# A change to a kernel

A Trainium2 kernel in raw Bass. Each change is traced through the code before it is run; then its result is given, and at the end why.

## The inputs

From the reference program:

~~~python
kernel_name = 'mk_metaformer_d1_conv_nhwc128_2e5e94'
_drawn_inputs = setup_inputs
def setup_inputs(seed: int = 0):
    np.random.seed(seed)
    _w = jnp.asarray
    def _rec_inputs():
        import jax
        import jax.numpy as jnp
        _gk = jax.random.key(seed)
        x = -0.000125 + 0.9999 * jax.random.normal(jax.random.fold_in(_gk, 1), (16, 128, 128, 128), jnp.float32)
        return x
    x = _rec_inputs()
    def _L0_conv_setup():
        import jax, jax.numpy as jnp
        import numpy as np
        DIM = 128
        WS = 4
        NUM_HEADS = 4
        key = jax.random.key(seed)
        k1, k2, k3, k4 = jax.random.split(key, 4)
        x = jax.random.normal(k1, (16, 128, 128, DIM), dtype=jnp.float32)
        w_qkv = jax.random.normal(k2, (DIM, 3 * DIM), dtype=jnp.float32) * (1.0 / np.sqrt(DIM))
        w_proj = jax.random.normal(k3, (DIM, DIM), dtype=jnp.float32) * (1.0 / np.sqrt(DIM))
        b_proj = jax.random.normal(k4, (DIM,), dtype=jnp.float32) * 0.01
        return {'x': x, 'w_qkv': w_qkv, 'w_proj': w_proj, 'b_proj': b_proj}
    _L0_conv_all = _L0_conv_setup()
    _L0_conv_in = {k: v for k, v in _L0_conv_all.items() if k in ('w_qkv', 'w_proj', 'b_proj', )}
    del _L0_conv_all
    def _L0_ffn_setup():
        import jax, jax.numpy as jnp
        import numpy as np
        B, S, D, E, H, O, K = (512, 2048, 128, 64, 512, 128, 8)
        key = jax.random.key(seed)
        k0, k1, k2, k3 = jax.random.split(key, 4)
        x = jax.random.normal(k0, (B, S, D), dtype=jnp.float32)
        gate_w = jax.random.normal(k1, (E, D), dtype=jnp.float32) * (1.0 / np.sqrt(D))
        gate_b = jnp.zeros((E,), dtype=jnp.float32)
        weight1 = jax.random.uniform(k2, (E, D + 1, H), dtype=jnp.float32, minval=-1.0, maxval=1.0) * (1.0 / np.sqrt(D + 1))
        weight2 = jax.random.uniform(k3, (E, H + 1, O), dtype=jnp.float32, minval=-1.0, maxval=1.0) * (1.0 / np.sqrt(H + 1))
        return {'x': x, 'gate_w': gate_w, 'gate_b': gate_b, 'weight1': weight1, 'weight2': weight2}
    _L0_ffn_all = _L0_ffn_setup()
    _L0_ffn_in = {k: v for k, v in _L0_ffn_all.items() if k in ('gate_w', 'gate_b', 'weight1', 'weight2', )}
    del _L0_ffn_all
    return {
        "x": x,
        "L0_conv_w_qkv": _L0_conv_in["w_qkv"],
        "L0_conv_w_proj": _L0_conv_in["w_proj"],
        "L0_conv_b_proj": _L0_conv_in["b_proj"],
        "L0_ffn_gate_w": _L0_ffn_in["gate_w"],
        "L0_ffn_gate_b": _L0_ffn_in["gate_b"],
        "L0_ffn_weight1": _L0_ffn_in["weight1"],
        "L0_ffn_weight2": _L0_ffn_in["weight2"],
    }
def setup_inputs(seed=0):
    import zlib
    import numpy as np
    out = dict(_drawn_inputs(seed))
    spreads = {'L0_ffn_gate_b': (0.0, 0.1)}
    factors = {'L0_conv_b_proj': 5.889,
     'L0_ffn_gate_w': 8.0,
     'L0_ffn_weight1': 8.0,
     'L0_ffn_weight2': 8.0}
    for name, (base, spread) in spreads.items():
        noise = np.random.default_rng([zlib.crc32(name.encode()), seed]).standard_normal(out[name].shape)
        drawn = base * np.exp(spread * noise) if base else spread * noise
        out[name] = jnp.asarray(drawn.astype(out[name].dtype))
    for name, factor in factors.items():
        out[name] = (out[name] * factor).astype(out[name].dtype)
    return out
~~~

## The kernel

This version passes the check below. Parts that the changes do not touch are left out, as marked.

~~~python
from contextlib import ExitStack
import concourse.bass as bass
from concourse import mybir
F32 = mybir.dt.float32
BF16 = mybir.dt.bfloat16
U32 = mybir.dt.uint32
ALU = mybir.AluOpType
ACT = mybir.ActivationFunctionType
X = mybir.AxisListType.X
P = 128
MASKED = -1e30
XT, QKV, SC, SM, PT, PV, ADD, LN2, GATE = 1, 2, 3, 4, 5, 6, 7, 8, 9
def metaformer_layer(nc, x, w_qkv, w_proj, b_proj, gate_w, gate_b, weight1, weight2, out):
    B, HH, WW, C = x.shape
    E, _, HID = weight1.shape
    HEADS = 4
    HD = C // HEADS
    J = 4
    BT = P * J
    S = HH * WW
    NBLK = B * S // BT
    CH = 8
    NCH = NBLK // CH
    QCH = NCH // B
    G = BT // 32
    K8 = 8
    PAIRS = B // 2
    NE = E // 8
    RING = 16
    SCALE = float(HD) ** -0.5
    assert C == P and E == 64 and HID == 4 * P and BT == 4 * WW and NBLK == CH * NCH
    x_blk = x.rearrange("b h w c -> (b h w) c").rearrange("(n p j) c -> n p (j c)", p=P, j=J)
    out_rows = out.rearrange("b h w c -> (b h w) c")
    out_blk = out_rows.rearrange("(n p j) c -> n p (j c)", p=P, j=J)
    expert_dram = nc.dram_tensor("expert_rows", (B, E, C), F32, kind="Internal").ap()
    ctx = ExitStack()
    with ctx:
        def sb(name, shape, dt=F32):
            return ctx.enter_context(nc.sbuf_tensor(name, shape, dt))
        def sem(name):
            return ctx.enter_context(nc.semaphore(name))
        arena_a = sb("arena_a", [P, 8192])
        arena_b = sb("arena_b", [P, 8192])
        arena_c = sb("arena_c", [P, 4096])
        arena_d = sb("arena_d", [P, 2048])
        xin = [arena_d[:, 512 * i:512 * i + 512] for i in range(4)]
# ... lines 47 to 52 left out
        kT = [arena_b[:, 7168 + 512 * i:7680 + 512 * i] for i in range(2)]
        v = [arena_c[:, 512 * i:512 * i + 512] for i in range(4)]
        pr = [arena_c[:, 2048 + 512 * i:2560 + 512 * i] for i in range(2)]
        pT = [arena_c[:, 3072 + 512 * i:3584 + 512 * i] for i in range(2)]
        gathered = arena_a[:, :].rearrange("p (n c) -> p n c", c=C)
        wsel = arena_b[:, :].rearrange("p (b n) -> p b n", b=PAIRS)
        onehot = arena_c[:, :].rearrange("p (n m) -> p n m", m=64)
        oT = [sb(f"oT{i}", [P, 512]) for i in range(2)]
        tn = [sb(f"tn{i}", [P, 512]) for i in range(2)]
        tnT = [sb(f"tnT{i}", [P, 512]) for i in range(2)]
        logits = sb("logits", [P, CH * 256])
        early = sb("early", [P, 1024])
# ... lines 65 to 69 left out
        gb2 = sb("gb2", [P, 1])
        ident = sb("ident", [P, P])
        mask_q = sb("mask_q", [P, P], BF16)
        mask_k = sb("mask_k", [P, 512], BF16)
# ... lines 74 to 93 left out
        sums = sb("sums", [P, NCH])
        b1_in = sb("b1_in", [E, HID])
        b1T = sb("b1T", [P, J, E])
        b2_sb = sb("b2_sb", [P, C])
        w1r = sb("w1r", [P, RING, HID])
        w2r = sb("w2r", [P, RING, HID])
        bank = [ctx.enter_context(nc.psum_tensor(f"bank{i}", [P, 512], F32)) for i in range(8)]
        ps_x, ps_q, ps_k, ps_v, ps_s, ps_o, ps_y, ps_t = bank
# ... lines 102 to 154 left out
        chunk_summed = sem("chunk_summed")
        w1_loaded = [sem(f"w1_loaded{i}") for i in range(RING)]
        w2_loaded = [sem(f"w2_loaded{i}") for i in range(RING)]
        biases_loaded = sem("biases_loaded")
        def slots(eng, step):
            for n in range(2 * CH):
                step(n, n % CH, lambda k, n=n: 0 <= n - k < NBLK, None)
            with eng.Fori(0, NCH - 2) as c:
                for u in range(CH):
                    step(CH * c + (2 * CH + u), u, lambda k: True, c)
            for n in range(NBLK, NBLK + CH + 6):
                step(n, n % CH, lambda k, n=n: 0 <= n - k < NBLK, n // CH - 2)
        def wait_uses(eng, s, n, u, k, ring, per, more=0):
            b = n - k
            if isinstance(b, int):
                if b // ring + 1 + more > 0:
                    eng.wait_ge(s[b % ring], per * (b // ring + 1 + more))
            else:
                off = 2 * CH + u - k
                c8 = n - (2 * CH + u)
                eng.wait_ge(s[off % ring], c8 * (per // ring) + per * (off // ring + 1 + more))
        def after(eng, s, value):
            if not isinstance(value, int) or value > 0:
                eng.wait_ge(s, value)
        def grouped(ap):
            return ap.rearrange("p (a g w) -> p a g w", a=16, w=2)
        def windows(ap):
            return ap.rearrange("p (g a w) -> p a g w", a=16, w=2)
        main = nc.Block()
        with main as block:
            @block.sync
            def _(sp):
# ... lines 187 to 194 left out
                for b in range(2):
                    sp.dma_start(xin[b], x_blk[b]).then_inc(x_loaded[b], 16)
                sp.dma_start(b1_in[:, :], weight1[:, C, :]).then_inc(biases_loaded, 16)
                for h in range(2):
                    sp.dma_start(b2_sb[64 * h:64 * h + 64, :], weight2[:, HID, :]).then_inc(biases_loaded, 16)
                sp.wait_ge(zeroed, 5)
                def step(n, u, has, chunk):
# ... lines 202 to 226 left out
                with sp.Fori(0, NCH - 3) as c:
                    for u in range(CH):
                        step(CH * c + (2 * CH + u), u, lambda k: True, None)
                for n in range(NBLK - CH, NBLK + CH):
                    step(n, n % CH, lambda k, n=n: 0 <= n - k < NBLK, None)
                    e = n - (NBLK - CH)
                    sp.dma_start(w1r[:, e, :], weight1[e, 0:C, :]).then_inc(w1_loaded[e], 16)
                    sp.dma_start(w2r[:, e, :], weight2[e, 0:HID, :].rearrange("(p a) o -> p (a o)", a=J))\
                      .then_inc(w2_loaded[e], 16)
                for i in range(8):
                    sp.wait_ge(stored[i], 16 * (NBLK // 8))
            @block.gpsimd
            def _(pool):
                pool.memset(ident[:, :], 0.0).then_inc(ident_zero, 1)
                pool.memset(arena_a[:, 4096:8192], 0.0).then_inc(zeroed, 1)
                pool.memset(arena_b[:, 0:4096], 0.0).then_inc(zeroed, 1)
# ... lines 243 to 245 left out
                pool.wait_ge(ident_zero, 1)
                pool.affine_select(out=ident[:, :], in_=ident[:, :], compare_op=ALU.not_equal, fill=1.0,
                                   base=0, pattern=[[-1, P]], channel_multiplier=1).then_inc(consts_set, 1)
                pool.wait_ge(consts_set, 4)
# ... lines 250 to 293 left out
            def _(pe):
                pe.wait_ge(consts_set, 4)
                pe.wait_ge(consts_loaded, 96)
                pe.transpose(ps_t[:, 0:E], gw_in[:, :], ident[0:E, 0:E]).then_inc(gw_turned, 1)
                pe.wait_ge(gwT_ready, 1)
                pe.wait_ge(biases_loaded, 48)
                for a in range(J):
                    ins = pe.transpose(ps_x[:, E * a:E * a + E], b1_in[:, a::J], ident[0:E, 0:E])
                ins.then_inc(gw_turned, 1)
                pe.wait_ge(gwT_ready, 2)
                pe.wait_ge(zeroed, 5)
                def step(n, u, has, chunk):
                    if has(QKV):
                        i = (u - QKV) % 2
                        pe.wait_ge(xnT_ready, n - QKV + 1)
                        after(pe, kT_ready, n - QKV)
                        pe.matmul(ps_k[:, :], w_sb[:, C:2 * C], xnT[i][:, :], start=True, stop=True)\
                          .then_inc(k_done, 1)
                    if has(XT):
                        pe.wait_ge(xn_ready, n - XT + 1)
                        after(pe, xnT_ready, n - XT)
                        for j in range(J):
                            ins = pe.transpose(ps_x[:, P * j:P * j + P], xn[(u - XT) % 2][:, P * j:P * j + P],
                                               ident[:, :])
                        ins.then_inc(x_turned, 1)
                    if has(QKV):
                        i = (u - QKV) % 2
                        after(pe, qT_ready, n - QKV)
                        pe.matmul(ps_q[:, :], w_sb[:, 0:C], xnT[i][:, :], start=True, stop=True)\
                          .then_inc(q_done, 1)
                    if has(GATE):
                        pe.wait_ge(tn_ready, n - GATE + 1)
                        after(pe, l_ready, n - GATE)
                        for j in range(J):
                            ins = pe.transpose(ps_t[:, P * j:P * j + P], tn[(u - GATE) % 2][:, P * j:P * j + P],
                                               ident[:, :])
                        ins.then_inc(t_turned, 1)
                    if has(PV):
# ... lines 332 to 336 left out
                        for t in range(J):
                            for h in range(HEADS):
                                m = P * t + HD * h
                                ins = pe.matmul(ps_o[HD * h:HD * h + HD, P * t:P * t + P], vv[:, m:m + HD],
                                                pb[:, :, m:m + 32], start=True, stop=True)
                        ins.then_inc(pv_done, 1)
                    if has(QKV):
                        i = (u - QKV) % 2
                        after(pe, v_ready, n - QKV)
                        for t in range(J):
                            ins = pe.matmul(ps_v[:, P * t:P * t + P], xnT[i][:, P * t:P * t + P],
                                            w_sb[:, 2 * C:3 * C], start=True, stop=True)
                        ins.then_inc(v_done, 1)
                    if has(SC):
# ... lines 351 to 353 left out
                        after(pe, shifted, n - SC)
                        pe.matmul(ps_s[:, :], mask_q[:, :], mask_k[:, :], start=True, stop=False,
                                  skip_group_check=True)
                        kk = kbd[i].rearrange("p (h m) -> p h m", h=HEADS)
                        for t in range(J):
                            for g in range(4):
                                m = 32 * (4 * t + g)
                                ins = pe.matmul(ps_s[32 * g:32 * g + 32, P * t:P * t + P], qT[i][:, m:m + 32],
                                                kk[:, :, m:m + 32], start=False, stop=(t == 3),
                                                skip_group_check=True)
                        ins.then_inc(scored, 1)
                    if has(PV):
                        pe.wait_ge(oT_ready, n - PV + 1)
                        after(pe, t_ready, n - PV)
                        for j in range(J):
                            ins = pe.matmul(ps_y[:, P * j:P * j + P], oT[(u - PV) % 2][:, P * j:P * j + P],
                                            wp_sb[:, :], start=True, stop=True)
                        ins.then_inc(y_done, 1)
                    if has(GATE):
                        pe.wait_ge(tnT_ready, n - GATE + 1)
                        for hf in range(2):
                            ins = pe.matmul(ps_t[64 * hf:64 * hf + 64, 0:256], gwT[:, :],
                                            tnT[(u - GATE) % 2][:, 256 * hf:256 * hf + 256], start=True, stop=True)
                        ins.then_inc(gate_done, 1)
                slots(pe, step)
            @block.scalar
            def _(act):
                act.wait_ge(consts_set, 4)
                nc.scalar.activation(early[:, 0:1], ident[:, 0:1], ACT.Exp).then_inc(exp_primed, 1)
                act.wait_ge(exp_primed, 1)
                act.sem_inc(chunk_summed, 1)
                act.wait_ge(gw_turned, 1)
                nc.scalar.activation(gwT[:, :], ps_t[:, 0:E], ACT.Copy).then_inc(gwT_ready, 1)
                act.wait_ge(gw_turned, 2)
                nc.scalar.activation(b1T[:, :, :], ps_x[:, 0:J * E].rearrange("p (a e) -> p a e", a=J), ACT.Copy)\
                    .then_inc(gwT_ready, 1)
                act.wait_ge(gwT_ready, 2)
                def step(n, u, has, chunk):
# ... lines 392 to 401 left out
                    if has(QKV):
                        i = (u - QKV) % 2
                        act.wait_ge(k_done, n - QKV + 1)
                        if has(QKV + 2):
                            wait_uses(act, kbd_moved, n, u, QKV + 2, 2, 64)
                        nc.scalar.activation(kT[i], ps_k[:, :], ACT.Copy).then_inc(kT_ready, 1)
                    if has(XT):
                        act.wait_ge(x_turned, n - XT + 1)
                        if has(XT + 2):
                            act.wait_ge(v_done, n - XT - 2 + 1)
                        nc.scalar.activation(windows(xnT[(u - XT) % 2]), grouped(ps_x[:, :]), ACT.Copy)\
                            .then_inc(xnT_ready, 1)
                    if has(SM):
# ... lines 415 to 417 left out
                    if has(QKV):
                        i = (u - QKV) % 2
                        act.wait_ge(q_done, n - QKV + 1)
                        if has(QKV + 2):
                            act.wait_ge(scored, n - QKV - 2 + 1)
                        nc.scalar.activation(qT[i], ps_q[:, :], ACT.Copy).then_inc(qT_ready, 1)
                    if has(GATE):
                        act.wait_ge(t_turned, n - GATE + 1)
                        if has(GATE + 2):
                            act.wait_ge(gate_done, n - GATE - 2 + 1)
                        nc.scalar.activation(
                            tnT[(u - GATE) % 2][:, :].rearrange("c (f p a) -> c a f p", f=2, a=2),
                            ps_t[:, :].rearrange("c (a f p) -> c a f p", a=2, f=2), ACT.Copy).then_inc(tnT_ready, 1)
                    if has(PV):
                        act.wait_ge(pv_done, n - PV + 1)
                        if has(PV + 2):
                            act.wait_ge(y_done, n - PV - 2 + 1)
                        nc.scalar.activation(grouped(oT[(u - PV) % 2][:, :]), windows(ps_o[:, :]), ACT.Copy)\
                            .then_inc(oT_ready, 1)
                    if has(QKV):
                        act.wait_ge(v_done, n - QKV + 1)
                        if has(QKV + 4):
                            act.wait_ge(pv_done, n - QKV - 4 + 1)
                        nc.scalar.activation(v[(u - QKV) % 4], ps_v[:, :], ACT.Copy).then_inc(v_ready, 1)
                    if has(0):
                        i = u % 2
# ... lines 444 to 451 left out
                    if u == 7 and has(GATE + 6):
                        act.wait_ge(l_ready, n - GATE - 3 + 1)
                        if chunk is not None:
                            act.wait_ge(chunk_summed, chunk + 2)
                        nc.scalar.activation(logits[:, 0:1024], early[:, :], ACT.Copy).then_inc(early_copied, 1)
                    if u == 5 and chunk is not None:
                        act.wait_ge(negm_ready, chunk + 1)
# ... lines 459 to 554 left out
                            dve.wait_ge(tn_ready, n - LN2 - 2 + 1)
                        dve.scalar_tensor_tensor(out=nmr[i][:, lo:hi], in0=mean2[i][:, lo:hi], scalar=-0.5,
                                                 in1=rstd[i][:, lo:hi], op0=ALU.mult, op1=ALU.mult)\
                           .then_inc(nmr_ready, 1)
                    if u == 1 and chunk is not None:
                        dve.max(v8[:, :], logits[:, :]).then_inc(v8_ready, 1)
                    if u == 4 and chunk is not None:
                        dve.wait_ge(v8_ready, chunk + 1)
                        dve.wait_ge(chunk_summed, chunk + 1)
                        dve.tensor_scalar(negm[:, :], v8[:, 0:1], -1.0, None, ALU.mult).then_inc(negm_ready, 1)
                        dve.max_index(i8[:, :], v8[:, :], logits[:, :]).then_inc(i8_ready, 1)
                        dve.tensor_copy(vals[:, bass.ds(8 * chunk, 8)], v8[:, :])
                        dve.wait_ge(i8_ready, chunk + 1)
                        dve.tensor_scalar(toks[:, bass.ds(8 * chunk, 8)], i8[:, :], 2.0, half[:, 0:1],
                                          ALU.mult, ALU.add).then_inc(chunk_kept, 1)
                slots(dve, step)
        cand_v, cand_t = (arena_d[:, 512 * i:512 * i + 512].rearrange("p (b f m) -> p b f m", b=PAIRS, f=2)
                          for i in range(2))
        cand_s = sb("cand_s", [P, PAIRS, 2, 4])
        chunk_base = arena_b[:, 0:NCH * K8].rearrange("p (c k) -> p c k", k=K8)
        iota64 = sb("iota64", [P, 64])
        earlier = arena_d[:, 1024:2048]
        top_m = sb("top_m", [P, PAIRS])
        rel_m = sb("rel_m", [P, PAIRS, 8])
        den = sb("den", [P, PAIRS])
        rden = sb("rden", [P, PAIRS])
        top_v = sb("top_v", [P, PAIRS, K8])
        top_i = sb("top_i", [P, PAIRS, K8], U32)
        top_f = sb("top_f", [P, 64])
        top_p = sb("top_p", [P, 64])
        tokf = sb("tokf", [P, 64])
        toku = sb("toku", [P, 64], U32)
        twice = sb("twice", [P, 64])
        put_f = sb("put_f", [P, 64])
        put_u = sb("put_u", [P, 64], U32)
        g_raw = sb("g_raw", [P, 64, 6])
        g_mv = sb("g_mv", [P, 64, 2])
        g_var = sb("g_var", [P, 64])
        g_rstd = sb("g_rstd", [P, 64])
        g_coef = sb("g_coef", [P, 64])
        g_mean = sb("g_mean", [P, 64])
        g_off = sb("g_off", [P, PAIRS])
        TOKENS_AT = {1: (3,), 3: (4,), 5: (5,), 7: (6,)}
        STATS = (0, 1, 2), (3, 4, 5), (6, 7)
        pooled = tn[0], tn[1]
        pooledT = arena_c[:, 1024:2048].rearrange("p (b r e) -> p b r e", r=2, e=E)
        hid = oT
        tok_rows = logits[:, 0:1024], logits[:, 1024:2048]
        hits = early
        outs = [arena_c[:, 2048 + 512 * i:2560 + 512 * i].rearrange("p (a o) -> p a o", a=J) for i in range(2)]
        expert_out = arena_c[:, 0:1024].rearrange("p (b c) -> p b c", c=C)
        spare = sb("spare", [P, 1])
        tail_consts = sem("tail_consts")
        based = sem("based")
        cands_moved = sem("cands_moved")
        d_step = sem("d_step")
        m_shift = sem("m_shift")
        m_exp = sem("m_exp")
        v_shift = sem("v_shift")
        v_exp = sem("v_exp")
        toku_ready = sem("toku_ready")
        gathers_in = [sem(f"gathers_in{b}") for b in range(PAIRS)]
        h_copied = sem("h_copied")
        g_var_ready = sem("g_var_ready")
        g_rstd_ready = sem("g_rstd_ready")
        pooled_ready = sem("pooled_ready")
        pooled_turned = sem("pooled_turned")
        pooledT_ready = sem("pooledT_ready")
        h_done = sem("h_done")
        h_biased = sem("h_biased")
        h_ready = sem("h_ready")
        o_done = sem("o_done")
        o_copied = sem("o_copied")
        o_stored = [sem(f"o_stored{i}") for i in range(2)]
        eo_loaded = sem("eo_loaded")
        eo_ready = sem("eo_ready")
        tokr_done = sem("tokr_done")
        tokr_copied = sem("tokr_copied")
        tokr_used = sem("tokr_used")
        wsel_ready = sem("wsel_ready")
        put_ready = sem("put_ready")
        rows_done = sem("rows_done")
        rows_added = sem("rows_added")
        rows_put = sem("rows_put")
        ps_h, ps_e, ps_r, ps_w = bank[0:2], bank[2:4], bank[4:6], bank[6:8]
        cv64 = cand_v[:, :, :, :].rearrange("p b f m -> p b (f m)")
        ct64 = cand_t[:, :, :, :].rearrange("p b f m -> p b (f m)")
        cs8 = cand_s[:, :, :, :].rearrange("p b f q -> p b (f q)")
        cm8 = cand_v[:, :, :, :].rearrange("p b f (q k) -> p b (f q) k", k=K8)[:, :, :, 0]
        with nc.Block() as block:
            @block.sync
            def _(sp):
                sp.wait_ge(based, 1)
                for par in range(2):
                    for hf in range(2):
                        d, s = slice(64 * par, 64 * par + 64), slice(64 * hf, 64 * hf + 64)
                        sp.dma_start(cand_v[d, :, hf, :],
                                     vals[s, :].rearrange("p (b r m) -> p b r m", r=2, m=4 * K8)[:, :, par, :])\
                          .then_inc(cands_moved, 16)
                        sp.dma_start(cand_t[d, :, hf, :],
                                     toks[s, :].rearrange("p (b r m) -> p b r m", r=2, m=4 * K8)[:, :, par, :])\
                          .then_inc(cands_moved, 16)
                        sp.dma_start(cand_s[d, :, hf, :],
                                     sums[s, :].rearrange("p (b r m) -> p b r m", r=2, m=4)[:, :, par, :])\
                          .then_inc(cands_moved, 16)
                for e in range(RING, E):
                    sp.wait_ge(o_done, (e - RING) // 8 + 1)
                    sp.dma_start(w1r[:, e % RING, :], weight1[e, 0:C, :]).then_inc(w1_loaded[e % RING], 16)
                    sp.dma_start(w2r[:, e % RING, :], weight2[e, 0:HID, :].rearrange("(p a) o -> p (a o)", a=J))\
                      .then_inc(w2_loaded[e % RING], 16)
                for i in range(2):
                    sp.wait_ge(o_stored[i], 128)
                for par in range(2):
                    sp.dma_start(expert_out[64 * par:64 * par + 64, :, :],
                                 expert_dram.rearrange("(b r) e o -> r e b o", r=2)[par])\
                      .then_inc(eo_loaded, 16)
            @block.gpsimd
            def _(pool):
                pool.iota(chunk_base[:, :, :], pattern=[[2 * 256 * CH, NCH], [0, K8]], base=0, channel_multiplier=0,
                          allow_small_or_imprecise_dtypes=True).then_inc(tail_consts, 1)
                pool.iota(iota64[:, :], pattern=[[1, 64]], base=0, channel_multiplier=0,
                          allow_small_or_imprecise_dtypes=True).then_inc(tail_consts, 1)
                pool.memset(earlier[:, :], 1.0).then_inc(tail_consts, 1)
                pool.wait_ge(tail_consts, 3)
                last = earlier[:, (K8 - 1) * P:]
                pool.affine_select(out=last, in_=last, compare_op=ALU.is_gt, fill=0.0, base=0,
                                   pattern=[[-1, P]], channel_multiplier=1).then_inc(tail_consts, 1)
                def gather(b):
                    pool.wait_ge(toku_ready, b + 1)
                    for n in range(K8 * b, K8 * b + K8):
                        pool.indirect_dma_start(gathered[:, n, :], None, out_rows,
                                                bass.IndirectOffsetOnAxis(ap=toku[:, n:n + 1], axis=0))\
                            .then_inc(gathers_in[b], 16)
                def rstd_of(i):
                    n = slice(K8 * STATS[i][0], K8 * STATS[i][-1] + K8)
                    pool.wait_ge(g_var_ready, i + 1)
                    pool.tensor_tensor(g_rstd[:, n], g_var[:, n], minus_half[:, n], ALU.pow)\
                        .then_inc(g_rstd_ready, 1)
                for b in range(PAIRS):
                    gather(b)
                    if b == 4:
                        rstd_of(0)
                rstd_of(1)
                rstd_of(2)
                for g in range(NE):
                    pool.wait_ge(h_copied, g + 1)
                    hv = hid[g % 2][:, :].rearrange("p (e a b) -> p e a b", e=8, a=J)
                    pool.tensor_tensor(hv, hv, b1T[:, :, 8 * g:8 * g + 8].rearrange("p a e -> p e a").unsqueeze(3)
                                       .to_broadcast([P, 8, J, B]), ALU.add).then_inc(h_biased, 1)
                for b in range(PAIRS):
                    for q in range(2):
                        pool.wait_ge(rows_added, 2 * b + q + 1)
                        if q == 0:
                            pool.wait_ge(put_ready, b + 1)
                        for k in range(4):
                            n = K8 * b + 4 * q + k
                            pool.indirect_dma_start(out_rows, bass.IndirectOffsetOnAxis(ap=put_u[:, n:n + 1], axis=0),
                                                    gathered[:, n, :], None, bounds_check=B * S - 1,
                                                    oob_is_err=False).then_inc(rows_put, 16)
                pool.wait_ge(rows_put, 64 * 16)
            @block.vector
            def _(dve):
                count = [0]
                def keep(ins):
                    count[0] += 1
                    ins.then_inc(d_step, 1)
                def kept():
                    dve.wait_ge(d_step, count[0])
                dve.wait_ge(tail_consts, 4)
                t3 = toks[:, :].rearrange("p (c k) -> p c k", k=K8)
                dve.tensor_tensor(t3, t3, chunk_base[:, :, :], ALU.add).then_inc(based, 1)
                dve.wait_ge(cands_moved, 12 * 16)
                keep(dve.tensor_reduce(top_m[:, :], cv64, X, ALU.max))
                kept()
                dve.tensor_tensor(rel_m[:, :, :], cm8, top_m[:, :].unsqueeze(2).to_broadcast([P, PAIRS, 8]),
                                  ALU.subtract).then_inc(m_shift, 1)
                for b in range(PAIRS):
                    ins = dve.max(top_v[:, b, :], cv64[:, b, :])
                keep(ins)
                kept()
                for b in range(PAIRS):
                    ins = dve.max_index(top_i[:, b, :], top_v[:, b, :], cv64[:, b, :])
                keep(ins)
                kept()
                keep(dve.tensor_copy(top_f[:, :], top_i[:, :, :].rearrange("p b k -> p (b k)")))
                kept()
                for b in range(PAIRS):
                    o = onehot[:, K8 * b:K8 * b + K8, :]
# ... lines 743 to 807 left out
                def select(b):
                    rows = tok_rows[b % 2]
                    dve.wait_ge(tokr_copied, b + 1)
                    for k in range(K8):
                        n = K8 * b + k
                        dst = wsel[:, b, :] if k == 0 else hits[:, :]
                        keep(dve.tensor_scalar(dst, rows, tokf[:, n:n + 1], top_p[:, n:n + 1],
                                               ALU.is_equal, ALU.mult))
                        if k:
                            kept()
                            keep(dve.tensor_tensor(wsel[:, b, :], wsel[:, b, :], hits[:, :], ALU.add))
                            kept()
# ... lines 820 to 835 left out
                def add_rows(b):
                    for q in range(2):
                        n = K8 * b + 4 * q
                        dve.wait_ge(rows_done, 2 * b + q + 1)
                        rows = gathered[:, n:n + 4, :].rearrange("p n c -> p (n c)")
                        dve.tensor_tensor(rows, ps_r[q][:, :], rows, ALU.add).then_inc(rows_added, 1)
                select(0)
                stats(0)
                find_first(0)
                pool_rows(0)
                select(1)
                stats(1)
                stats(2)
                pool_rows(1)
                pool_rows(2)
                find_first(1)
                for b in range(2, PAIRS - 2):
                    select(b)
                    find_first(b)
                select(PAIRS - 2)
                dve.wait_ge(eo_loaded, 32)
                dve.tensor_tensor(expert_out[:, :, :], expert_out[:, :, :],
                                  b2_sb[:, :].unsqueeze(1).to_broadcast([P, PAIRS, C]), ALU.add)\
                   .then_inc(eo_ready, 1)
                add_rows(0)
                find_first(PAIRS - 2)
                add_rows(1)
                add_rows(2)
                select(PAIRS - 1)
                add_rows(3)
                add_rows(4)
                find_first(PAIRS - 1)
                for b in range(5, PAIRS):
                    add_rows(b)
            @block.scalar
            def _(act):
                act.wait_ge(m_shift, 1)
                nc.scalar.activation(rel_m[:, :, :], rel_m[:, :, :], ACT.Exp).then_inc(m_exp, 1)
                act.wait_ge(v_shift, 1)
                nc.scalar.activation(top_p[:, :], top_p[:, :], ACT.Exp).then_inc(v_exp, 1)
                def rows_of_tokens(b):
                    if b >= 2:
                        act.wait_ge(tokr_used, b - 1)
                    for q in range(2):
                        act.wait_ge(tokr_done, 2 * b + q + 1)
                        ins = nc.scalar.activation(tok_rows[b % 2][:, 512 * q:512 * q + 512], ps_w[q][:, :], ACT.Copy)
                    ins.then_inc(tokr_copied, 1)
                for b in range(3):
                    rows_of_tokens(b)
                for q in range(2):
                    act.wait_ge(pooled_turned, q + 1)
                    nc.scalar.activation(pooledT[:, 4 * q:4 * q + 4, :, :].rearrange("p b r e -> p (b r e)"),
                                         ps_e[q][:, :], ACT.Copy).then_inc(pooledT_ready, 1)
                for g in range(NE):
                    act.wait_ge(h_done, g + 1)
                    if g >= 2:
                        act.wait_ge(o_done, g - 1)
                    nc.scalar.activation(hid[g % 2][:, :], ps_h[g % 2][:, :], ACT.Copy).then_inc(h_copied, 1)
                    for b in TOKENS_AT.get(g, ()):
                        rows_of_tokens(b)
                    act.wait_ge(h_biased, g + 1)
                    nc.scalar.activation(hid[g % 2][:, :], hid[g % 2][:, :], ACT.Gelu).then_inc(h_ready, 1)
                    if g % 2:
                        big = g // 2
                        act.wait_ge(o_done, g + 1)
                        if big >= 2:
                            act.wait_ge(o_stored[big % 2], 64)
                        for q in range(4):
                            nc.scalar.activation(outs[big % 2][32 * q:32 * q + B, :, :].rearrange("p a o -> p (a o)"),
                                                 ps_e[big % 2][32 * q:32 * q + B, :], ACT.Copy).then_inc(o_copied, 1)
                        act.wait_ge(o_copied, 4 * (big + 1))
                        for q in range(4):
                            act.dma_start(expert_dram[:, 16 * big + q:16 * big + 16:4, :],
                                          outs[big % 2][32 * q:32 * q + B, :, :]).then_inc(o_stored[big % 2], 16)
                rows_of_tokens(PAIRS - 1)
            @block.tensor
            def _(pe):
                pe.wait_ge(toku_ready, PAIRS)
                def rows_of_tokens(b):
                    for q in range(2):
                        if b:
                            pe.wait_ge(tokr_copied, b)
                        for k in range(4):
                            n = K8 * b + 4 * q + k
                            ins = pe.matmul(ps_w[q][:, P * k:P * k + P], tokf[:, n:n + 1].to_broadcast([P, P]),
                                            ident[:, :], start=True, stop=True)
                        ins.then_inc(tokr_done, 1)
                def hidden(g):
                    if g >= 2:
                        pe.wait_ge(h_copied, g - 1)
                    for m in range(8):
                        e = 8 * g + m
                        pe.wait_ge(w1_loaded[e % RING], 16 * (e // RING + 1))
                        for a in range(J):
                            ins = pe.matmul(ps_h[g % 2][:, (J * m + a) * B:(J * m + a + 1) * B],
                                            w1r[:, e % RING, a::J],
                                            pooledT[:, :, :, e], start=True, stop=True)
                    ins.then_inc(h_done, 1)
                def expert_rows(g):
                    pe.wait_ge(h_ready, g + 1)
                    big = g // 2
                    if g % 2 == 0 and big >= 2:
                        pe.wait_ge(o_copied, 4 * (big - 1))
                    for m in range(8):
                        e = 8 * g + m
                        pe.wait_ge(w2_loaded[e % RING], 16 * (e // RING + 1))
                        q, col = e % 4, (e % 16) // 4
                        for a in range(J):
                            ins = pe.matmul(ps_e[big % 2][32 * q:32 * q + B, C * col:C * col + C],
                                            hid[g % 2][:, (J * m + a) * B:(J * m + a + 1) * B],
                                            w2r[:, e % RING, C * a:C * a + C], start=(a == 0), stop=(a == J - 1))
                    ins.then_inc(o_done, 1)
                for b in range(3):
                    rows_of_tokens(b)
                for q in range(2):
                    pe.wait_ge(pooled_ready, 2 + q)
                    for b in range(4):
                        ins = pe.transpose(ps_e[q][:, P * b:P * b + P], pooled[q][:, C * b:C * b + C], ident[:, :])
                    ins.then_inc(pooled_turned, 1)
                pe.wait_ge(pooledT_ready, 2)
                hidden(0)
                for g in range(NE):
                    for b in TOKENS_AT.get(g, ()):
                        rows_of_tokens(b)
                    if g + 1 < NE:
                        hidden(g + 1)
                    expert_rows(g)
                rows_of_tokens(PAIRS - 1)
                pe.wait_ge(eo_ready, 1)
                for b in range(PAIRS):
                    pe.wait_ge(put_ready, b + 1)
                    for q in range(2):
                        if b:
                            pe.wait_ge(rows_added, 2 * (b - 1) + q + 1)
                        for k in range(4):
                            ins = pe.matmul(ps_r[q][:, C * k:C * k + C],
                                            wsel[:, b, P * (4 * q + k):P * (4 * q + k) + P],
                                            expert_out[:, b, :], start=True, stop=True)
                        ins.then_inc(rows_done, 1)
_INS = ["x", "L0_conv_w_qkv", "L0_conv_w_proj", "L0_conv_b_proj", "L0_ffn_gate_w", "L0_ffn_gate_b",
        "L0_ffn_weight1", "L0_ffn_weight2"]
def kernel(**inputs):
    import numpy as _np
    import concourse.bacc as _bacc
    from concourse.bass_utils import run_bass_kernel_spmd as _run
    nc = _bacc.Bacc("TRN2", target_bir_lowering=False, num_devices=1)
    arrays, args = {}, []
    for name in _INS:
        a = _np.ascontiguousarray(inputs[name])
        arrays[f"in_{name}"] = a
        args.append(nc.dram_tensor(f"in_{name}", a.shape, mybir.dt.from_np(a.dtype), kind="ExternalInput").ap())
    args.append(nc.dram_tensor("out_0", inputs["x"].shape, F32, kind="ExternalOutput").ap())
    metaformer_layer(nc, *args)
    r = _run(nc, [arrays], core_ids=[0])
    return r.results[0]["out_0"]
~~~

## The check

Each version is built for the chip and then run in the instruction-level simulator with its race detector on. The run must end, and the outputs must be finite and agree with the reference within bounds. A version can fail by a data race, a semaphore race, a deadlock, NaN or inf, wrong values, a read of memory that it has not written, or a refusal by the build. The simulator fills memory that was never written with NaN and refuses most reads of bytes that still belong to an earlier tile. The race detector takes semaphore waits and drains, with what follows from them, as order. Queue order serves between TensorE's matmuls and transposes, except in the row-tile case below; on another engine it does not order a compute instruction's write after an earlier compute instruction's read, whatever the distance. It also counts as data races, when nothing orders them, two engines on one PSUM bank and 32-partition quadrant, reads included; two matmuls from different row tiles of one tiling mode into one bank and quadrant; and two Pool instructions in which different Q7 cores both read or both write the same 16 partitions, the cores being counted from each operand's start partition. A wait on an engine's compute instruction covers its earlier compute instructions. Most reads of SBUF or PSUM bytes last written under another tensor's name are refused, padding included.

## Change 1, to the kernel above

~~~diff
--- before.py
+++ after.py
@@ -594,14 +594,15 @@
         g_coef = sb("g_coef", [P, 64])
         g_mean = sb("g_mean", [P, 64])
         g_off = sb("g_off", [P, PAIRS])
-        TOKENS_AT = {1: (3,), 3: (4,), 5: (5,), 7: (6,)}
+        TOKENS_AT = {0: (3,), 3: (4,), 5: (5,), 7: (6,)}
         STATS = (0, 1, 2), (3, 4, 5), (6, 7)
         pooled = tn[0], tn[1]
-        pooledT = arena_c[:, 1024:2048].rearrange("p (b r e) -> p b r e", r=2, e=E)
+        pooledT = arena_c[:, 1024:1040 + B * E]
         hid = oT
+        h_rows = tnT
         tok_rows = logits[:, 0:1024], logits[:, 1024:2048]
         hits = early
-        outs = [arena_c[:, 2048 + 512 * i:2560 + 512 * i].rearrange("p (a o) -> p a o", a=J) for i in range(2)]
+        outs = [arena_c[:, 3072 + 512 * i:3584 + 512 * i].rearrange("p (a o) -> p a o", a=J) for i in range(2)]
         expert_out = arena_c[:, 0:1024].rearrange("p (b c) -> p b c", c=C)
         spare = sb("spare", [P, 1])
         tail_consts = sem("tail_consts")
@@ -615,6 +616,8 @@
         toku_ready = sem("toku_ready")
         gathers_in = [sem(f"gathers_in{b}") for b in range(PAIRS)]
         h_copied = sem("h_copied")
+        h_turned = sem("h_turned")
+        h_placed = sem("h_placed")
         g_var_ready = sem("g_var_ready")
         g_rstd_ready = sem("g_rstd_ready")
         pooled_ready = sem("pooled_ready")
@@ -657,11 +660,15 @@
                         sp.dma_start(cand_s[d, :, hf, :],
                                      sums[s, :].rearrange("p (b r m) -> p b r m", r=2, m=4)[:, :, par, :])\
                           .then_inc(cands_moved, 16)
-                for e in range(RING, E):
-                    sp.wait_ge(o_done, (e - RING) // 8 + 1)
-                    sp.dma_start(w1r[:, e % RING, :], weight1[e, 0:C, :]).then_inc(w1_loaded[e % RING], 16)
-                    sp.dma_start(w2r[:, e % RING, :], weight2[e, 0:HID, :].rearrange("(p a) o -> p (a o)", a=J))\
-                      .then_inc(w2_loaded[e % RING], 16)
+                for g in range(RING // 8, NE):
+                    for e in range(8 * g, 8 * g + 8):
+                        if e % 4 == 0:
+                            sp.wait_ge(h_done, (e - RING) // 4 + 1)
+                        sp.dma_start(w1r[:, e % RING, :], weight1[e, 0:C, :]).then_inc(w1_loaded[e % RING], 16)
+                    sp.wait_ge(o_done, g - RING // 8 + 1)
+                    for e in range(8 * g, 8 * g + 8):
+                        sp.dma_start(w2r[:, e % RING, :], weight2[e, 0:HID, :].rearrange("(p a) o -> p (a o)", a=J))\
+                          .then_inc(w2_loaded[e % RING], 16)
                 for i in range(2):
                     sp.wait_ge(o_stored[i], 128)
                 for par in range(2):
@@ -697,7 +704,7 @@
                 rstd_of(1)
                 rstd_of(2)
                 for g in range(NE):
-                    pool.wait_ge(h_copied, g + 1)
+                    pool.wait_ge(h_placed, 2 * g + 2)
                     hv = hid[g % 2][:, :].rearrange("p (e a b) -> p e a b", e=8, a=J)
                     pool.tensor_tensor(hv, hv, b1T[:, :, 8 * g:8 * g + 8].rearrange("p a e -> p e a").unsqueeze(3)
                                        .to_broadcast([P, 8, J, B]), ALU.add).then_inc(h_biased, 1)
@@ -884,13 +891,24 @@
                     rows_of_tokens(b)
                 for q in range(2):
                     act.wait_ge(pooled_turned, q + 1)
-                    nc.scalar.activation(pooledT[:, 4 * q:4 * q + 4, :, :].rearrange("p b r e -> p (b r e)"),
-                                         ps_e[q][:, :], ACT.Copy).then_inc(pooledT_ready, 1)
+                    nc.scalar.activation(
+                        pooledT[:, 0:B * E].rearrange("p (e m) -> p e m", m=B)[:, :, 8 * q:8 * q + 8],
+                        ps_e[q][:, :].rearrange("p (m e) -> p e m", e=E), ACT.Copy).then_inc(pooledT_ready, 1)
+                nc.scalar.activation(pooledT[:, B * E:], ident[:, 0:B], ACT.Copy).then_inc(pooledT_ready, 1)
                 for g in range(NE):
-                    act.wait_ge(h_done, g + 1)
-                    if g >= 2:
-                        act.wait_ge(o_done, g - 1)
-                    nc.scalar.activation(hid[g % 2][:, :], ps_h[g % 2][:, :], ACT.Copy).then_inc(h_copied, 1)
+                    for h in range(2):
+                        act.wait_ge(h_done, 2 * g + h + 1)
+                        if g:
+                            act.wait_ge(h_turned, 2 * (g - 1) + h + 1)
+                        nc.scalar.activation(h_rows[h][:, :], ps_h[h][:, :], ACT.Copy).then_inc(h_copied, 1)
+                    for h in range(2):
+                        act.wait_ge(h_turned, 2 * g + h + 1)
+                        if g >= 2:
+                            act.wait_ge(o_done, g - 1)
+                        nc.scalar.activation(
+                            hid[g % 2][:, 256 * h:256 * h + 256].rearrange("p (q a b) -> p q a b", q=4, a=J),
+                            ps_r[h][:, :].rearrange("p (a q d b) -> p q a d b", a=J, q=4, d=2)[:, :, :, 0, :],
+                            ACT.Copy).then_inc(h_placed, 1)
                     for b in TOKENS_AT.get(g, ()):
                         rows_of_tokens(b)
                     act.wait_ge(h_biased, g + 1)
@@ -921,16 +939,22 @@
                                             ident[:, :], start=True, stop=True)
                         ins.then_inc(tokr_done, 1)
                 def hidden(g):
-                    if g >= 2:
-                        pe.wait_ge(h_copied, g - 1)
-                    for m in range(8):
-                        e = 8 * g + m
-                        pe.wait_ge(w1_loaded[e % RING], 16 * (e // RING + 1))
+                    for h in range(2):
+                        if g:
+                            pe.wait_ge(h_copied, 2 * (g - 1) + h + 1)
+                        for q in range(4):
+                            e = 8 * g + 4 * h + q
+                            pe.wait_ge(w1_loaded[e % RING], 16 * (e // RING + 1))
+                            ins = pe.matmul(ps_h[h][32 * q:32 * q + 32, :],
+                                            pooledT[:, B * e:B * e + 32], w1r[:, e % RING, :], start=True, stop=True)
+                        ins.then_inc(h_done, 1)
+                    for h in range(2):
+                        pe.wait_ge(h_copied, 2 * g + h + 1)
+                        if g:
+                            pe.wait_ge(h_placed, 2 * (g - 1) + h + 1)
                         for a in range(J):
-                            ins = pe.matmul(ps_h[g % 2][:, (J * m + a) * B:(J * m + a + 1) * B],
-                                            w1r[:, e % RING, a::J],
-                                            pooledT[:, :, :, e], start=True, stop=True)
-                    ins.then_inc(h_done, 1)
+                            ins = pe.transpose(ps_r[h][:, P * a:P * a + P], h_rows[h][:, a::J], ident[:, :])
+                        ins.then_inc(h_turned, 1)
                 def expert_rows(g):
                     pe.wait_ge(h_ready, g + 1)
                     big = g // 2
@@ -952,7 +976,7 @@
                     for b in range(4):
                         ins = pe.transpose(ps_e[q][:, P * b:P * b + P], pooled[q][:, C * b:C * b + C], ident[:, :])
                     ins.then_inc(pooled_turned, 1)
-                pe.wait_ge(pooledT_ready, 2)
+                pe.wait_ge(pooledT_ready, 3)
                 hidden(0)
                 for g in range(NE):
                     for b in TOKENS_AT.get(g, ()):
~~~

### Trace

**Step 1. The hunks, in order.**
- `TOKENS_AT` moves pair 3 from group 1 to group 0.
- `pooledT` becomes `arena_c[:, 1024:2064]`, flat. `h_rows` names `tnT`. `outs` moves to columns 3072:4096 of `arena_c`.
- New semaphores are `h_turned` and `h_placed`.
- SP: the expert weight loads are split. `w1r` reuse is gated by `h_done`, `w2r` reuse by `o_done`.
- Pool: the bias add waits on `h_placed` at 2g+2.
- ACT: `pooledT` is written expert-major with a 16-column tail from `ident`. Each group gets two copies `ps_h[h]` to `h_rows[h]`, then two copies `ps_r[h]` to `hid[g % 2]`.
- PE: `hidden(g)` does four 32-column matmuls per half into `ps_h[h]`, then four transposes per half into `ps_r[h]`. The `pooledT_ready` wait becomes 3.

**Step 2. Layout of pooledT.** `ps_e[q]` has columns 128*b + 64*r + e, so viewed as `(m e)` it gives m = 2b+r, with 8 values. These go to `[:, e, 8q:8q+8]`, so token 8q+m of expert e sits at column 16e+8q+m. `pooledT[:, B*e:B*e+32]` holds 16 tokens of expert e and 16 of expert e+1. For e = 63 the range is 1008:1040, and its last 16 columns come from `ident[:, 0:B]`. All of it is written and finite, and `pe.wait_ge(pooledT_ready, 3)` covers all three writes.

**Step 3. Are the new matmuls legal?** The stationary operand is [128, 32], the moving operand `w1r[:, e % RING, :]` is [128, 512], and the output is one whole bank on partitions 32q to 32q+31. Start partitions 0, 32, 64 and 96 are column tiles. K is 128, so there is a single row tile, and the four outputs use four separate quadrants. The Trainium skill's PSUM page clears `has_written` per bank and quadrant, so each `start=True` stays within its own quadrant. Nothing is wrong here.

**Step 4. Does the transposed result land where the expert matmul expects it?** `h_rows[h][:, a::J]` takes hidden index 4p+a, so the transpose puts it on partition p, as the old `w1r[:, e, a::J]` stationary did. Column 128a + 32q + 16d + b with d = 0 goes to 256h + 64q + 16a + b. `expert_rows` reads `(J*m+a)*B` with m = 4h+q, which is 256h + 64q + 16a. The values agree.

**Step 5. Buffer moves.** `pooledT` reaches column 2064, and `outs` now starts at 3072, so they are disjoint; `expert_out` ends at 1024. In the printed lines, columns 3072:4096 held `pT` in the first block and `onehot` in the second. `outs` is written only after PE passed `pe.wait_ge(toku_ready, PAIRS)`. `find_first`, `pool_rows` and `stats` are partly left out, so whether they touch these columns or `tnT` is not judged.

**Step 6. Weight ring.** For e = 16, SP waits for `h_done` at 1, that is, the matmuls of experts 0 to 3. For e = 20 it waits for 2, covering 4 to 7. For e = 60 the value is 12, covering experts 44 to 47, the previous users of slots 12 to 15. `w2r` for g = 2 waits for `o_done` at 1, covering experts 0 to 7. Reuse is ordered by the completions it needs.

**Step 7. Reuse of ps_h, h_rows, ps_r and hid.**
- `ps_h[h]` for group g waits for `h_copied` at 2(g-1)+h+1, which is the copy of that half in group g-1.
- `h_rows[h]` is rewritten after `h_turned` at 2(g-1)+h+1.
- `ps_r[h]` is rewritten after `h_placed` at 2(g-1)+h+1.
- `hid[g % 2]` is rewritten after `o_done` at g-1, the expert matmuls of group g-2.
- Pool's add waits for both placements.

As races these are closed. Whether the waits can all be met is a separate question.

**Step 8. Group 0 by hand.** PE `hidden(0)` raises `h_done` to 2 and waits for `h_copied` at 1. ACT copies, raising it to 1 and 2. PE transposes, raising `h_turned` to 1 and 2, and ACT places, raising `h_placed` to 2.

PE's loop at g = 0 does `rows_of_tokens(3)`, needing `tokr_copied` at 3, which ACT already gave. ACT then does tokens 3, needing `tokr_used` at 2. The increment is in a left-out part of the DVE code; `select(0)` and `select(1)` both stand ahead of `pool_rows(2)`.

PE goes on to `hidden(1)`: `h_done` becomes 3 and 4, then it waits for `h_copied` at 3. ACT does the Gelu for g = 0, skips the `if g % 2` part, enters g = 1 and copies, giving 3 and 4. PE transposes, ACT places (`h_placed` 4), and PE runs `expert_rows(0)`, so `o_done` is 1.

**Step 9. Group 1, where ACT has its odd branch.** PE at g = 1 has no tokens now and enters `hidden(2)` before `expert_rows(1)`:

`if g + 1 < NE: hidden(g + 1)` and then `expert_rows(g)`.

In `hidden(2)` the first half waits for `h_copied` at 3 and 4, both met, and `h_done` rises to 5 and 6. The second half then runs `pe.wait_ge(h_copied, 2 * g + h + 1)` with g = 2 and h = 0, so it needs 5.

ACT, at g = 1, has copied twice (`h_copied` is 4), placed, waited for `h_biased` at 2 and done the Gelu (`h_ready` 2). It then runs the unchanged line `act.wait_ge(o_done, g + 1)`, which needs `o_done` at 2. Its fifth copy belongs to the g = 2 iteration, behind this wait.

Can `o_done` reach 2 otherwise? Its only increment is the `ins.then_inc(o_done, 1)` at the end of `expert_rows`, and the second one is `expert_rows(1)`. That stands on PE's queue after `hidden(2)`, which is itself held at `h_copied` 5. Can `h_copied` reach 5 otherwise? Its only increment is ACT's copy to `h_rows`. So PE waits for ACT and ACT waits for PE.

In the old code `hidden(2)` waited only for `h_copied` at `g - 1` = 1, so PE passed it and reached `expert_rows(1)`. The new wait for the same group's copy closes the cycle.

**Step 10. Does any schedule avoid it?** Both waits sit on their engine's own instruction stream. The Trainium skill's TensorE page lets only weight loads move ahead, while matmuls stay in program order, so `expert_rows(1)` cannot run first. Timing of the DMAs, DVE and Pool does not enter. SP stalls too, once it reaches w2 of group 3, which needs `o_done` at 2.

**Step 11. Weighing.** Layouts, bank use and reuse waits in the printed lines hold up to group 1. The fault met on every schedule is the cycle in Step 9: PE at `h_copied` 5 inside `hidden(2)`, ACT at `o_done` 2. No race or wrong operand was found ahead of it. The forecast is a hang in the second block, with `h_copied` at 4 and `o_done` at 1.

Verdict before the run: it deadlocks (chance of passing: 2 in 100).

### Result

The version deadlocked.

~~~text
DeadlockException: Deadlock detected!
simulate(): machine quiescent with 27 timeline(s) still parked — deadlock:
  core 0 I-4975: parked on SemWait { wait: SyncWait { sync_type: semaphore, id: 227, ant_name: Some("o_done"), wait_mode: sem_ge_imm, wait_value: Some(2), wait_reg: None }, receive_overhead_ns: 0 }
  core 0 I-5281: parked on SemWait { wait: SyncWait { sync_type: semaphore, id: 218, ant_name: Some("h_placed"), wait_mode: sem_ge_imm, wait_value: Some(6), wait_reg: None }, receive_overhead_ns: 35 }
  core 0 I-6052: parked on SemWait { wait: SyncWait { sync_type: semaphore, id: 234, ant_name: Some("tokr_copied"), wait_mode: sem_ge_imm, wait_value: Some(5), wait_reg: None }, receive_overhead_ns: 7 }
[cut]
~~~

## Trying a fix

Step 9 found it: PE waits in `hidden(2)` for `h_copied` 5, ACT for `o_done` 2. By numbering, the printed `o_done` 2 is likely SP's; Pool waits for `h_placed` 6 (g = 2), DVE's `select(4)` for `tokr_copied` 5. PE's and ACT's lines are cut. The transposes must follow `expert_rows(g)`.

~~~diff
--- before.py
+++ after.py
@@ -949,4 +949,5 @@
                                             pooledT[:, B * e:B * e + 32], w1r[:, e % RING, :], start=True, stop=True)
                         ins.then_inc(h_done, 1)
+                def turned(g):
                     for h in range(2):
                         pe.wait_ge(h_copied, 2 * g + h + 1)
@@ -979,4 +980,5 @@
                 pe.wait_ge(pooledT_ready, 3)
                 hidden(0)
+                turned(0)
                 for g in range(NE):
                     for b in TOKENS_AT.get(g, ()):
@@ -985,4 +987,6 @@
                         hidden(g + 1)
                     expert_rows(g)
+                    if g + 1 < NE:
+                        turned(g + 1)
                 rows_of_tokens(PAIRS - 1)
                 pe.wait_ge(eo_ready, 1)
~~~

PE now waits for the next group's copies only after `expert_rows(g)`, so at g = 1 `o_done` reaches 2, ACT leaves its odd branch and raises `h_copied` to 5. All counts stay unchanged, and SP's waits for `h_done` and `o_done` remain behind work PE can reach. The risk is a fault the hang hid, above all a left-out use of `arena_c` columns 3072:4096 or of `tnT`. Chance of passing: 84 in 100.

The patched version passed the check.

The patched version passed the simulator's check and was not run on a chip. The patch cures the cycle and keeps the change's layouts. It gives up having the next group's transposes ahead of `expert_rows(g)`. "The transposes must follow `expert_rows(g)`" is too strong: ACT's odd branch could instead wait for `o_done` after its next group's copies and placements, untested here. The pass also shows no fault from the left-out uses of `arena_c` or `tnT`.

## Why change 1 failed

The deciding rule comes from the code: each engine runs its waits in its own order, so a cycle forms when each awaited increment stands behind the other engine's wait. ACT's wait in its odd branch also stands in the passing kernel. There `hidden(g + 1)` waited for no copy of its own group, so PE reached `expert_rows(g)`. A chip would hang as well (not run).

The trace in hindsight. Step 9 decided it, and its cycle and values hold.

One side remark in Step 9 is false: in the old code `hidden(2)` "waited only for `h_copied` at `g - 1` = 1". It also waited for `w1_loaded` at 32 for experts 16 to 23, which SP fed after `o_done` 1. Those waits could be met, so the conclusion stands.

Step 10's SP stall recounts correctly. Step 8's `tokr_used` rested on left-out DVE lines; the passing run shows that this wait is met. Step 5 left the use of `tnT` and `arena_c` in unseen lines open. The patched version keeps those moves, which settles them for the simulator.

To carry over. When a stage that waits for another engine's copy of its own group is added to a software-pipelined helper, run both engines' queues through the first iteration that takes the conditional branch, and check that the two awaited increments do not both stand behind the other engine's wait; one of them alone may.
